# A change to a kernel

A Trainium2 kernel in Tile for eight cores. Each change is traced through the code before it is run; then its result is given, and at the end why.

## The inputs

From the reference program:

~~~python
kernel_name = 'mk_hybrid_d1_jaxref_r4_0cc6c8'
~~~

The reference program's inputs, by name, type and shape, before any split over the cores:

~~~text
L0_attn_a_hidden_states: bfloat16 [4, 1024, 512]
L0_attn_a_Wq: bfloat16 [512, 512]
L0_attn_a_Wk: bfloat16 [512, 512]
L0_attn_a_Wv: bfloat16 [512, 512]
L0_attn_a_Wo: bfloat16 [512, 512]
L0_attn_a_gamma: bfloat16 [32]
L0_attn_a_beta: bfloat16 [32]
L0_attn_b_Wqkv_w: bfloat16 [576, 512]
L0_attn_b_Wqkv_b: bfloat16 [576]
L0_attn_b_out_w: bfloat16 [512, 512]
L0_attn_b_out_b: bfloat16 [512]
L0_ffn_W_gate: bfloat16 [16, 512]
L0_ffn_W_qkv: bfloat16 [1536, 512]
~~~

## The kernel

This version passes the check below. Parts that the changes do not touch are left out, as marked.

~~~python
import math
import concourse.bass as bass
import concourse.tile as tile
from concourse import mybir
from concourse.kernels.custom_comms.operand import DstId, remote_transfer
from concourse.libnrt import PhysicalAddress, get_dma_mask_from_physical, logical_to_physical_core_id
BF = mybir.dt.bfloat16
F32 = mybir.dt.float32
U32 = mybir.dt.uint32
ALU = mybir.AluOpType
ACTF = mybir.ActivationFunctionType
POOL = mybir.EngineType.Pool
SP = mybir.EngineType.SP
B, T, C, H, D = 4, 1024, 512, 16, 32
NJ = 4
NT = 8
NEG = -1.0e30
SCALE = 1.0 / math.sqrt(D)
I32 = mybir.dt.int32
RZ_MIN, RZ_MAX = 1.0e-30, 1.0e18
def input_shard_spec():
    return {}
def _popcount(m):
    return bin(m).count("1")
def _recompute(tc, ins, out):
# ... lines 26 to 28 left out
    def pool(**kw):
        cm = tc.tile_pool(**kw)
        p = cm.__enter__()
        ctxs.append(cm)
        return p
# ... lines 34 to 38 left out
    V, A = nc.vector, nc.scalar
    ident = fc.tile([128, 128], BF, name="f_ident")
# ... lines 41 to 43 left out
    neg = fc.tile([128, 2 * T], F32, name="f_neg")
# ... lines 45 to 47 left out
    keep = fc.tile([128, 2 * T], BF, name="f_keep")
# ... lines 49 to 51 left out
    mhalf = fc.tile([128, H], F32, name="f_mhalf")
    nc.gpsimd.memset(mhalf[:], -0.5)
    iota = fc.tile([128, H], F32, name="f_iota")
    nc.gpsimd.iota(iota[:], pattern=[[1, H]], base=0, channel_multiplier=0, allow_small_or_imprecise_dtypes=True)
    def bcast(name, src, n):
        row = fc.tile([1, n], BF, name=name + "r")
        nc.sync.dma_start(out=row[:], in_=src.rearrange("(o d) -> o d", o=1))
        one = fc.tile([1, 128], BF, name=name + "1")
        V.memset(one[:], 1.0)
        t = fc.tile([128, n], F32, name=name)
        for c in range(0, n, 512):
            w = min(512, n - c)
            ps = pb.tile([128, 512], F32, name="f_ps", tag="p")
            nc.tensor.matmul(ps[:, 0:w], lhsT=one[:], rhs=row[:, c:c + w], start=True, stop=True)
            V.tensor_copy(out=t[:, c:c + w], in_=ps[:, 0:w])
        return t
# ... lines 68 to 71 left out
    def load_T(name, src, n):
        t = fc.tile([128, 4, n], BF, name=name)
        for o in range(0, n, 128):
            w = min(128, n - o)
            raw = fw.tile([128, C], BF, name="f_raw", tag="raw")
            nc.sync.dma_start(out=raw[0:w, :], in_=src[o:o + w, :])
            ps = pt.tile([128, 8, 128], BF, name="f_pt", tag="t")
            for c in range(4):
                nc.tensor.transpose(ps[:, c, 0:w], raw[0:w, 128 * c:128 * c + 128], ident[0:w, 0:w])
            V.tensor_copy(out=t[:, :, o:o + w], in_=ps[:, 0:4, 0:w])
        return t
    wqT, wkT, wvT, woT = (load_T("f_" + n, ins["L0_attn_a_" + n], C) for n in ("Wq", "Wk", "Wv", "Wo"))
# ... lines 84 to 87 left out
    X = fc.tile([128, 8, C], F32, name="f_X")
    QT = fc.tile([128, 4, T], BF, name="f_QT")
    KT = fc.tile([128, 4, T], BF, name="f_KT")
    VV = fc.tile([128, 8, C], BF, name="f_VV")
    def x_of(t):
        return X[:, bass.ds(t, 1), :].rearrange("p o c -> p (o c)")
    def transpose(dst, src, n):
        ps = pt.tile([128, 8, 128], BF, name="f_pt", tag="t")
        for c in range(n):
            nc.tensor.transpose(ps[:, c, :], src[:, 128 * c:128 * c + 128], ident[:])
        V.tensor_copy(out=dst, in_=ps[:, 0:n, :])
    def small(n, name, dt=F32):
        return fw.tile([128, n], dt, name="f_" + name, tag=name)
    def norm(x, out):
        st, mv, ve, rs, nb = small(6, "st"), small(2, "mv"), small(1, "ve"), small(1, "rs"), small(1, "nb")
        V.bn_stats(out=st[:], in_=x)
        V.bn_aggr(out=mv[:], in_=st[:])
        V.tensor_scalar(out=ve[:], in0=mv[:, 1:2], scalar1=1e-5, scalar2=None, op0=ALU.add)
        nc.gpsimd.tensor_tensor(out=rs[:], in0=ve[:], in1=mhalf[:, 0:1], op=ALU.pow)
        V.scalar_tensor_tensor(out=nb[:], in0=mv[:, 0:1], scalar=-1.0, in1=rs[:], op0=ALU.mult, op1=ALU.mult)
        V.tensor_scalar(out=out, in0=x, scalar1=rs[:, 0:1], scalar2=nb[:, 0:1], op0=ALU.mult, op1=ALU.add)
    def proj(xT, wT, c0, n):
        ps = pb.tile([128, 512], F32, name="f_ps", tag="p")
        for c in range(4):
            nc.tensor.matmul(ps[:, 0:n], lhsT=xT[:, c, :], rhs=wT[:, c, c0:c0 + n], start=(c == 0), stop=(c == 3))
        return ps
    def heads(ap):
        return ap.rearrange("p (h d) -> p h d", d=D)
    def over_d(ap):
        return ap[:].unsqueeze(2).broadcast_to([128, H, D])
    def feature_map(ps, scale):
        f, f2 = small(C, "f"), small(C, "f2")
        gb = gamma[:].unsqueeze(1).broadcast_to([128, H, D])
        bb = beta[:].unsqueeze(1).broadcast_to([128, H, D])
        V.tensor_tensor(out=heads(f[:]), in0=heads(ps[:, 0:C]), in1=gb, op=ALU.mult)
        V.tensor_tensor(out=heads(f[:]), in0=heads(f[:]), in1=bb, op=ALU.add)
        mu, va = small(H, "mu"), small(H, "va")
        V.tensor_reduce(out=mu[:], in_=heads(f[:]), axis=mybir.AxisListType.X, op=ALU.add)
        V.tensor_scalar(out=mu[:], in0=mu[:], scalar1=1.0 / D, scalar2=None, op0=ALU.mult)
        V.tensor_tensor(out=heads(f[:]), in0=heads(f[:]), in1=over_d(mu), op=ALU.subtract)
        V.tensor_tensor(out=f2[:], in0=f[:], in1=f[:], op=ALU.mult)
        V.tensor_reduce(out=va[:], in_=heads(f2[:]), axis=mybir.AxisListType.X, op=ALU.add)
        V.tensor_scalar(out=va[:], in0=va[:], scalar1=1.0 / D, scalar2=1e-5, op0=ALU.mult, op1=ALU.add)
        nc.gpsimd.tensor_tensor(out=va[:], in0=va[:], in1=mhalf[:], op=ALU.pow)
        V.tensor_scalar(out=va[:], in0=va[:], scalar1=scale, scalar2=None, op0=ALU.mult)
        o = small(C, "fm", BF)
        V.tensor_tensor(out=heads(o[:]), in0=heads(f[:]), in1=over_d(va), op=ALU.mult)
        return o
    def keys_shared(t, k32):
        k4 = small(128, "k4", BF)
        V.tensor_copy(out=k4[:].rearrange("p (r d) -> p r d", r=4), in_=k32.unsqueeze(1).broadcast_to([128, 4, D]))
        transpose(KT[:, 0:1, bass.ds(t * 128, 128)], k4, 1)
    def project(l, t):
        xn = small(C, "xn", BF)
        norm(x_of(t), xn[:])
        xT = fw.tile([128, 4, 128], BF, name="f_xT", tag="xT")
# ... lines 144 to 146 left out
        if l == 0:
            q = feature_map(proj(xT, wqT, 0, C), SCALE)
            transpose(KT[:, :, bass.ds(t * 128, 128)], feature_map(proj(xT, wkT, 0, C), 1.0), 4)
            V.tensor_copy(out=v_t, in_=proj(xT, wvT, 0, C)[:])
        elif l == 2:
            V.tensor_tensor(out=q[:], in0=proj(xT, wbT, 0, C)[:], in1=bqkv[:, 0:C], op=ALU.add)
            kv = small(2 * D, "kv")
            V.tensor_tensor(out=kv[:], in0=proj(xT, wbT, C, 2 * D)[:, 0:2 * D], in1=bqkv[:, C:C + 2 * D], op=ALU.add)
            keys_shared(t, kv[:, 0:D])
            V.tensor_copy(out=v_t[:, 0:D], in_=kv[:, D:2 * D])
        else:
# ... lines 158 to 162 left out
            V.tensor_copy(out=ixf[:], in_=ix[:, 0:1])
            V.tensor_scalar(out=nm[:], in0=mx[:, 0:1], scalar1=-1.0, scalar2=None, op0=ALU.mult)
            A.activation(out=eg[:], in_=lg[:], func=ACTF.Exp, bias=nm[:, 0:1], accum_out=sg[:])
            V.reciprocal(out=sg[:], in_=sg[:])
            V.tensor_scalar(out=ind[:], in0=iota[:], scalar1=ixf[:, 0:1], scalar2=None, op0=ALU.is_equal)
            V.tensor_copy(out=q[:], in_=proj(xT, wfT, 0, C)[:])
            f, s32 = small(C, "f"), small(D, "s32")
            for w in range(2):
                V.tensor_tensor(out=heads(f[:]), in0=heads(proj(xT, wfT, (1 + w) * C, C)[:]), in1=over_d(ind), op=ALU.mult)
                V.tensor_reduce(out=s32[:], in_=f[:].rearrange("p (h d) -> p d h", d=D), axis=mybir.AxisListType.X,
                                op=ALU.add)
                if w == 0:
                    keys_shared(t, s32[:])
                else:
                    V.tensor_scalar(out=v_t[:, 0:D], in0=s32[:], scalar1=sg[:, 0:1], scalar2=None, op0=ALU.mult)
        transpose(QT[:, :, bass.ds(t * 128, 128)], q, 4)
    def attend(l, t):
        ctx = small(C, "ctx", BF if l % 2 == 0 else F32)
        q_t = fw.tile([128, 4, 128], BF, name="f_qt", tag="qt")
        V.tensor_copy(out=q_t[:], in_=QT[:, :, bass.ds(t * 128, 128)])
        for h in range(H):
            r = slice(32 * (h % 4), 32 * (h % 4) + 32)
            S = pa.tile([128, T], F32, name="f_S", tag="S")
# ... lines 186 to 189 left out
            if l == 0:
                A.activation(out=P[:], in_=S[:], func=ACTF.Square)
                V.tensor_tensor(out=P[:], in0=P[:], in1=keep[:, bass.ds(T - 128 * t, T)], op=ALU.mult)
                V.tensor_reduce(out=z[:], in_=P[:], axis=mybir.AxisListType.X, op=ALU.add)
                V.tensor_scalar(out=z[:], in0=z[:], scalar1=1e-5, scalar2=None, op0=ALU.add)
            else:
                s, m = small(T, "s"), small(1, "m")
                V.scalar_tensor_tensor(out=s[:], in0=S[:], scalar=SCALE, in1=neg[:, bass.ds(T - 128 * t, T)],
                                       op0=ALU.mult, op1=ALU.add)
                V.tensor_reduce(out=m[:], in_=s[:], axis=mybir.AxisListType.X, op=ALU.max)
                V.tensor_scalar(out=m[:], in0=m[:], scalar1=-1.0, scalar2=None, op0=ALU.mult)
                A.activation(out=P[:], in_=s[:], func=ACTF.Exp, bias=m[:, 0:1], accum_out=z[:])
            V.reciprocal(out=z[:], in_=z[:])
            PT = fw.tile([128, 8, 128], BF, name="f_PT", tag="PT")
            transpose(PT[:], P, 8)
            ps = pb.tile([128, 512], F32, name="f_ps", tag="p")
            v0 = D * h if l == 0 else 0
            for k in range(8):
                nc.tensor.matmul(ps[:, 0:D], lhsT=PT[:, k, :], rhs=VV[:, k, v0:v0 + D], start=(k == 0), stop=(k == 7))
            V.tensor_scalar(out=ctx[:, D * h:D * h + D], in0=ps[:, 0:D], scalar1=z[:, 0:1], scalar2=None, op0=ALU.mult)
        x = x_of(t)
        if l % 2 == 0:
            cT = fw.tile([128, 4, 128], BF, name="f_cT", tag="xT")
            transpose(cT[:], ctx, 4)
            V.tensor_tensor(out=x, in0=proj(cT, woT if l == 0 else wboT, 0, C)[:], in1=x, op=ALU.add)
            if l == 2:
                V.tensor_tensor(out=x, in0=x, in1=bo[:], op=ALU.add)
        else:
            V.tensor_tensor(out=x, in0=x, in1=ctx[:], op=ALU.add)
    outf = out.rearrange("b t c -> (b t) c")
    with tc.For_i(0, B) as b:
        with tc.For_i(0, 8) as t:
            xb = small(C, "xb", BF)
            nc.sync.dma_start(out=xb[:], in_=hs[bass.ds(b * T + t * 128, 128), :])
            V.tensor_copy(out=x_of(t), in_=xb[:])
        for l in range(4):
            with tc.For_i(0, 8) as t:
                project(l, t)
            with tc.For_i(0, 8) as t:
                attend(l, t)
        with tc.For_i(0, 8) as t:
            xb = small(C, "xb", BF)
            V.tensor_copy(out=xb[:], in_=x_of(t))
            nc.sync.dma_start(out=outf[bass.ds(b * T + t * 128, 128), :], in_=xb[:])
    for cm in reversed(ctxs):
        cm.__exit__(None, None, None)
def kernel(tc: tile.TileContext, ins: dict, outs: list) -> None:
    nc = tc.nc
# ... lines 238 to 245 left out
    def pool(**kw):
        cm = tc.tile_pool(**kw)
        p = cm.__enter__()
        ctxs.append(cm)
        return p
    const = pool(name="const", bufs=1)
    big = pool(name="big", bufs=1)
    work = pool(name="work", bufs=2)
    small = pool(name="small", bufs=4)
    pp = pool(name="pp", bufs=7)
    ps_s = pool(name="ps_s", bufs=2, space=bass.MemoryType.PSUM)
    ps_o = pool(name="ps_o", bufs=2, space=bass.MemoryType.PSUM)
    ps_w = pool(name="ps_w", bufs=2, space=bass.MemoryType.PSUM)
    sp_pid = nc.sync.partition_id()
    sp_own = nc.sync.snap((sp_pid // 2) * T + sp_pid % 2)
    def rows(i0, n):
        return hs[bass.ds(sp_own + 2 * i0, n, step=2), :]
    def t4(name):
        return big.tile([128, 4, C], BF, name=name, tag="t4", bufs=1)
    def ld_w(eng, dst, src):
        eng.dma_start(out=dst[:], in_=src.rearrange("(o p) c -> p o c", p=128))
    xres = [big.tile([128, C], BF, name="xres%d" % j) for j in range(NJ)]
    wk = t4("wk")
    grow = const.tile([1, 3, 4, D], BF, name="grow")
    def ld_row4(eng, i, src):
        eng.dma_start(out=grow[:, i, :, :], in_=src.rearrange("(o d) -> o d", o=1).unsqueeze(1).broadcast_to([1, 4, D]))
    nc.sync.dma_start(out=xres[0][:], in_=rows(0, 128))
    ld_row4(nc.scalar, 0, gamma_d)
# ... lines 274 to 277 left out
    raw = big.tile([128, 4, C], BF, name="raw")
    def ld_raw(i, half, src, w0, grouped=False):
        for k in range(2) if grouped else (0,):
            n = 32 if grouped else 64
            first = sp_qrows + 128 * k if grouped else sp_rows + w0
            nc.sync.dma_start(out=raw[64 * half + n * k:64 * half + n * k + n, i, :], in_=src[bass.ds(first, n), :])
    ld_raw(3, 0, wv_d, 0)
    ld_raw(3, 1, wq_d, 0, True)
# ... lines 286 to 294 left out
    wg = big.tile([16, C], BF, name="wg")
    nc.sync.dma_start(out=wg[:], in_=wg_d[:, :])
    wbkv = big.tile([64, C], BF, name="wbkv")
    bqrow = const.tile([1, 4, 128], BF, name="bqrow")
    bvrow = const.tile([1, D], BF, name="bvrow")
    borow = const.tile([1, C], BF, name="borow")
# ... lines 301 to 307 left out
    ident = const.tile([128, 128], BF, name="ident")
# ... lines 309 to 312 left out
    qz = [big.tile([128, 4, 4, 128], BF, name="qz%d" % i) for i in range(5)]
    ones_row = const.tile([1, 128], BF, name="ones_row")
    nc.vector.memset(ones_row[:], 1.0)
    mhalf = const.tile([128, 8], F32, name="mhalf")
    nc.gpsimd.memset(mhalf[:], -0.5)
    masks = const.tile([128, 2, 2, 64], BF, name="masks")
    mask01 = const.tile([128, 2, 64], BF, name="mask01")
# ... lines 320 to 328 left out
    cen = const.tile([128, 128], BF, name="cen")
    cng = const.tile([128, 128], BF, name="cng")
    blk = const.tile([128, 4], BF, name="blk")
    vq_mat = const.tile([128, 128], BF, name="vq_mat")
# ... lines 333 to 335 left out
    nc.vector.tensor_scalar(out=cen[:].rearrange("p (g d) -> p g d", g=4),
                            in0=blk[:].unsqueeze(2).broadcast_to([128, 4, 32]),
                            scalar1=-1.0, scalar2=None, op0=ALU.mult)
    nc.vector.tensor_tensor(out=cen[:], in0=cen[:], in1=ident[:], op=ALU.add)
    nc.vector.tensor_copy(out=vq_mat[:, 0:64], in_=ident[:, 0:64])
    for i in range(2):
        nc.vector.memset(qz[i][:], 0.0)
    def column(dst, row):
        ps = ps_w.tile([128, 1], F32, name="ps_col", tag="w")
        nc.tensor.matmul(ps[:], lhsT=row, rhs=ones_row[:, 0:1], start=True, stop=True)
        nc.vector.tensor_copy(out=dst, in_=ps[:])
    def row4(i):
        return grow[:, i, :, :].rearrange("o r d -> o (r d)")
    gcolf = const.tile([128, 1], F32, name="gcolf")
    bcol = const.tile([128, 1], BF, name="bcol")
    bcolT = const.tile([128, 1], F32, name="bcolT")
    column(gcolf[:], row4(0))
    column(bcol[:], row4(1))
    cng_made = nc.vector.tensor_scalar(out=cng[:], in0=cen[:], scalar1=gcolf[:, 0:1], scalar2=None, op0=ALU.mult).ins
    nc.vector.tensor_copy(out=vq_mat[:, 64:128], in_=cng[:, 64:128])
    ps = ps_w.tile([128, 1], F32, name="ps_b", tag="w")
    nc.tensor.matmul(ps[:], lhsT=cen[:], rhs=bcol[:], start=True, stop=True)
    nc.vector.tensor_copy(out=bcolT[:], in_=ps[:])
    def by_group(dst):
        return dst.rearrange("p c (m g d) -> p c g m d", m=4, g=4)
    def transpose_w(dst, src, evac, grouped=False):
        for o0 in range(0, 4, 2):
            ps = ps_w.tile([128, 4, 2, 128], BF, name="ps_wt", tag="w")
            for o in range(2):
                for c in range(4):
                    nc.tensor.transpose(ps[:, c, o, :], src[:, o0 + o, c * 128:(c + 1) * 128], ident[:])
            if grouped:
                for o in range(2):
                    evac(by_group(dst)[:, :, o0 + o, :, :], ps[:, :, o, :].rearrange("p c (m d) -> p c m d", m=4))
            else:
                evac(dst[:, :, o0 * 128:(o0 + 2) * 128], ps[:].rearrange("p c o k -> p c (o k)"))
            yield
    def act_copy(o, i):
        nc.scalar.copy(out=o, in_=i)
    def dve_copy(o, i):
        mark["copy"] = nc.vector.tensor_copy(out=o, in_=i).ins
    def centred_weights(dst, src):
        for o0 in range(0, 4, 2):
            ps = ps_s.tile([128, 2, 4, 128], F32, name="ps_cw", tag="S")
            for o in range(2):
                for c in range(4):
                    nc.tensor.matmul(ps[:, o, c, :], lhsT=src[:, o0 + o, c * 128:(c + 1) * 128], rhs=cng[:],
                                     start=True, stop=True)
            for c in range(4):
                (act_copy, dve_copy)[c // 2](by_group(dst)[:, c, o0:o0 + 2, :, :],
                                             ps[:, :, c, :].rearrange("p g (m d) -> p g m d", m=4))
            yield
    mark = {}
    def layer_norm_T(x_ap, xT):
        st = small.tile([128, 2, 6], F32, name="st", tag="st")
        mv = small.tile([128, 2], F32, name="mv", tag="mv")
        rs = small.tile([128, 1], F32, name="rs", tag="rs")
        ve = small.tile([128, 1], F32, name="ve", tag="ve")
        nb = small.tile([128, 1], F32, name="nb", tag="nb")
        for i in range(2):
            nc.vector.bn_stats(out=st[:, i, :], in_=x_ap[:, 256 * i:256 * i + 256])
        nc.vector.bn_aggr(out=mv[:], in_=st[:].rearrange("p a s -> p (a s)"))
        nc.vector.tensor_scalar(out=ve[:], in0=mv[:, 1:2], scalar1=1e-5, scalar2=None, op0=ALU.add)
        mark["pow"] = nc.gpsimd.tensor_tensor(out=rs[:], in0=ve[:], in1=mhalf[:, 0:1], op=ALU.pow).ins
        yield
        nc.vector.scalar_tensor_tensor(out=nb[:], in0=mv[:, 0:1], scalar=-1.0, in1=rs[:], op0=ALU.mult, op1=ALU.mult)
        xn = work.tile([128, C], BF, name="xn", tag="xn", bufs=3)
        mark["xn"] = nc.vector.tensor_scalar(out=xn[:], in0=x_ap, scalar1=rs[:, 0:1], scalar2=nb[:, 0:1],
                                             op0=ALU.mult, op1=ALU.add).ins
        yield
        transpose_x(xT, xn, 0, 4)
        yield
    def transpose_x(dst, src, c0, n):
        ps = ps_w.tile([128, n, 128], BF, name="ps_xt%d" % n, tag="w")
        for c in range(n):
            nc.tensor.transpose(ps[:, c, :], src[:, (c0 + c) * 128:(c0 + c + 1) * 128], ident[:])
        nc.vector.tensor_copy(out=dst[:, c0:c0 + n, :], in_=ps[:])
    def new_xT():
        return work.tile([128, 4, 128], BF, name="xT", tag="xT", bufs=3)
    def new_qT(l, j):
        qTs[l, j] = work.tile([128, 4, 128], BF, name="qT", tag="qT", bufs=5)
        return qTs[l, j]
    def spread_q(l, j):
        for g in range(4):
            r = slice(32 * g, 32 * g + 32)
            mark["spread", l, j] = nc.vector.tensor_copy(out=qz[(l * NJ + j) % 5][r, g, :, :],
                                                         in_=qTs[l, j][r, :, :]).ins
    def proj_T(wT, xT):
        ps = ps_w.tile([128, 4, 128], F32, name="ps_pj", tag="w")
        for m in range(4):
            for c in range(4):
                nc.tensor.matmul(ps[:, m, :], lhsT=wT(c, m), rhs=xT[:, c, :],
                                 start=(c == 0), stop=(c == 3))
        return ps
    kT1 = [big.tile([128, 4, 4, 64], BF, name="kT1_%d" % j) for j in range(NJ)]
    V1 = [big.tile([128, 2, H, 33], BF, name="V1_%d" % j) for j in range(NJ)]
    kvT = [[big.tile([128, 4, 64], BF, name="kvT_%d_%d" % (l, j)) for j in range(NJ)] for l in range(1, 4)]
    Vx = [[big.tile([128, 2, 34], BF, name="Vx_%d_%d" % (l, j)) for j in range(NJ)] for l in range(1, 4)]
    G = [big.tile([128, 8, C + 2 * (j == 3)], BF, name="G_%d" % j) for j in range(NJ)]
    rz = const.tile([128, 3, NJ, H], F32, name="rz")
    good = const.tile([128, 3 * NJ * H], F32, name="good")
    good1 = const.tile([128, 9], F32, name="good1")
    ones_col = const.tile([128, 1], BF, name="ones_col")
    nc.gpsimd.memset(ones_col[:], 1.0)
    nc.gpsimd.memset(G[3][:, :, C:], 1.0)
    def judge(eng, dst, src):
        eng.tensor_scalar(out=dst, in0=src, scalar1=RZ_MIN, scalar2=None, op0=ALU.is_ge)
        eng.scalar_tensor_tensor(out=dst, in0=src, scalar=RZ_MAX, in1=dst, op0=ALU.is_le, op1=ALU.mult)
    def judge_rows(c):
        rzf = rz[:].rearrange("p l j h -> p (l j h)")
        n = 3 * NJ * H - 8
        if c == 0:
            judge(nc.vector, good[:, 0:n], rzf[:, 0:n])
            nc.vector.tensor_reduce(out=good1[:, 8:9], in_=good[:, 0:n], axis=mybir.AxisListType.X, op=ALU.min)
        else:
            judge(nc.vector, good1[:, 0:8], rzf[:, n:n + 8])
            nc.vector.tensor_reduce(out=G[3][:, 0, C:C + 1], in_=good1[:], axis=mybir.AxisListType.X, op=ALU.min)
# ... lines 453 to 457 left out
    mine = [big.tile([128, 4, 2, 64], BF, name="mine%d" % i) for i in range(4)]
    every = [big.tile([128, 8, 4, 2, 64], BF, name="every%d" % i) for i in range(4)]
    shared += [e[:] for e in every]
    def share_weights(cc, i):
        ps = ps_w.tile([128, 4, 128], F32 if i == 3 else BF, name="ps_sh", tag="w")
        for c in range(4):
            r = raw[:, i, c * 128:(c + 1) * 128]
            if i == 3:
                nc.tensor.matmul(ps[:, c, :], lhsT=r, rhs=vq_mat[:], start=True, stop=True)
            else:
                nc.tensor.transpose(ps[:, c, :], r, ident[:])
        (act_copy if i == 3 else dve_copy)(mine[i][:].rearrange("p c w k -> p c (w k)"), ps[:])
        sem = cc.sems[5 * NJ + 5 + i]
        cc.remote_dma_broadcast_einops(every[i][:].rearrange("p r c w k -> p r (c w k)"),
                                       mine[i][:].rearrange("p c w k -> p (c w k)"), remote_sem=sem,
                                       repeat="R p f -> S p R f")
        cc.wait_inc(sem, 16, acquire=[every[i][:]])
        yield
    def columns(wT):
        return lambda c, m: wT[:, c, m * 128:(m + 1) * 128]
    def lay_out(dst, i):
        for c in range(4):
            nc.gpsimd.tensor_copy(out=dst[:, c, :].rearrange("p (r k) -> p r k", r=8), in_=every[i][:, :, c, 0, :])
    def send_kv(cc, l, j, part=None):
        sem = cc.sems[(3 + part) * NJ + j if l == 0 else (l - 1) * NJ + j]
        n_inc = 0
        kk, vv = (kT1[j], V1[j][:].rearrange("p u h d -> p u (h d)")) if l == 0 else (kvT[l - 1][j], Vx[l - 1][j][:])
        pairs, acq = [], []
        if part != 1:
            for m in range(4) if l == 0 else (None,):
                kb = kk[:, m, :, :] if l == 0 else kk
                pairs += [(kb[:, 1, :], kb[:, 0, :]), (kb[:, 2, :], kb[:, 3, :])]
                acq.append(kb[:, 1:3, :])
        if part != 0:
            pairs += [(vv[64:128, 0, :], vv[0:64, 0, :]), (vv[0:64, 1, :], vv[64:128, 1, :])]
            acq += [vv[64:128, 0, :], vv[0:64, 1, :]]
        for arm in tc.SwitchCoreId([POOL], n=128):
            pa = arm.pa
            to = PhysicalAddress.from_phys(pa.phys ^ 1, node_id=arm.node_id_4)
            assert to.rid == pa.rid
            mask = get_dma_mask_from_physical(pa.phys, to.phys)
            engines = [e for e in range(16) if mask >> e & 1]
            k = min(len(pairs), len(engines))
            cut = [engines[i % k::k] for i in range(len(pairs))]
            n_inc = sum(len(es) for es in cut)
            cc.remote_dma_fused([
                remote_transfer(dst_ids=[DstId(rid=to.rid, pnc=to.pnc)], dma_engine_mask=sum(1 << e for e in es),
                                remote_sem=sem.sem, src=src, dst=dst) for es, (dst, src) in zip(cut, pairs)])
        cc.wait_inc(sem, n_inc, acquire=acq)
    wqT, wkT, wfqT, wbqT = (big.tile([128, 4, C], BF, name=n) for n in ("wqT", "wkT", "wfqT", "wbqT"))
    wgT = big.tile([128, 4, H], BF, name="wgT")
    wbkT = big.tile([128, 4, 4, D], BF, name="wbkT")
    wbvT = big.tile([128, 4, D], BF, name="wbvT")
    bk1 = const.tile([128, 1], F32, name="bk1")
    bq4 = const.tile([128, 4], F32, name="bq4")
    bo_bc = const.tile([128, C], BF, name="bo_bc")
    bv_bc = const.tile([128, D], F32, name="bv_bc")
    def prep_ffn():
        ps = ps_w.tile([128, 4, H], BF, name="ps_g", tag="w")
        for c in range(4):
            nc.tensor.transpose(ps[:, c, :], wg[:, c * 128:(c + 1) * 128], ident[0:16, 0:16])
        nc.vector.tensor_copy(out=wgT[:], in_=ps[:])
        lay_out(wfqT, 1)
        yield
    def prep_b():
        column(bk1[:], row4(2))
        for m in range(4):
            column(bq4[:, m:m + 1], bqrow[:, m, :])
        ps = ps_w.tile([128, C], F32, name="ps_bo", tag="w")
        nc.tensor.matmul(ps[:], lhsT=ones_row[:], rhs=borow[:], start=True, stop=True)
        nc.vector.tensor_copy(out=bo_bc[:], in_=ps[:])
        ps = ps_w.tile([128, D], F32, name="ps_bv", tag="w")
        nc.tensor.matmul(ps[:], lhsT=ones_row[:], rhs=bvrow[:], start=True, stop=True)
        nc.vector.tensor_copy(out=bv_bc[:], in_=ps[:])
        ps = ps_w.tile([128, 4, 64], BF, name="ps_kvt", tag="w")
        for c in range(4):
            nc.tensor.transpose(ps[:, c, :], wbkv[:, c * 128:(c + 1) * 128], ident[0:64, 0:64])
        kvt = work.tile([128, 4, 64], BF, name="kvt", tag="kg")
        nc.vector.tensor_copy(out=kvt[:], in_=ps[:])
        nc.gpsimd.tensor_copy(out=wbkT[:], in_=kvt[:, :, 0:32].unsqueeze(2).broadcast_to([128, 4, 4, 32]))
        nc.gpsimd.tensor_copy(out=wbvT[:], in_=kvt[:, :, 32:64])
        lay_out(wbqT, 2)
        yield
    epsq = const.tile([128, NJ, H], F32, name="epsq")
    def var_heads(sq):
        ps = ps_w.tile([128, H], F32, name="ps_var", tag="w")
        for m in range(4):
            nc.tensor.matmul(ps[:].rearrange("p (g m) -> p m g", m=4)[:, m, :], lhsT=sq[:, m, :], rhs=blk[:],
                             start=True, stop=True)
        return ps
    def pre_a(cc, j):
        xT = new_xT()
        yield from layer_norm_T(xres[j][:], xT)
        ps = proj_T(columns(wkT), xT)
        nc.vector.tensor_scalar(out=kT1[j][:, :, 0:4:3, :], in0=ps[:].rearrange("p m (u k) -> p m u k", u=2),
                                scalar1=bcolT[:, 0:1], scalar2=None, op0=ALU.add)
        sqk = work.tile([128, 4, 128], BF, name="sq", tag="sq")
        nc.scalar.activation(out=sqk[:], in_=ps[:], func=ACTF.Square, bias=bcolT[:, 0:1])
        send_kv(cc, 0, j, 0)
        yield
        ps_v = ps_w.tile([128, H, 32], F32, name="ps_v", tag="w")
        for c in range(4):
            nc.tensor.matmul(ps_v[:].rearrange("p h d -> p (h d)"), lhsT=xT[:, c, :], rhs=every[3][:, :, c, 0, :],
                             start=(c == 0), stop=(c == 3))
        ps = var_heads(sqk)
        rk2 = small.tile([128, H], F32, name="rk2", tag="rk2")
        nc.vector.tensor_scalar(out=rk2[:], in0=ps[:], scalar1=1e-5, scalar2=None, op0=ALU.add)
        nc.vector.reciprocal(out=rk2[:], in_=rk2[:])
        yield
        for u in range(2):
            r = slice(64 * u, 64 * u + 64)
            nc.vector.tensor_tensor(out=V1[j][r, u, :, 0:32], in0=ps_v[r, :, :],
                                    in1=rk2[r, :].unsqueeze(2).broadcast_to([64, H, 32]), op=ALU.mult)
            nc.vector.tensor_copy(out=V1[j][r, u, :, 32], in_=rk2[r, :])
        yield
        send_kv(cc, 0, j, 1)
        ps = proj_T(columns(wqT), xT)
        qT = new_qT(0, j)
        nc.vector.tensor_scalar(out=qT[:], in0=ps[:], scalar1=bcolT[:, 0:1], scalar2=None, op0=ALU.add)
        spread_q(0, j)
        sqq = work.tile([128, 4, 128], BF, name="sq", tag="sq")
        nc.scalar.activation(out=sqq[:], in_=ps[:], func=ACTF.Square, bias=bcolT[:, 0:1])
        yield
        ps = var_heads(sqq)
        nc.vector.tensor_scalar(out=epsq[:, j, :], in0=ps[:], scalar1=1e-5, scalar2=3.2e-4, op0=ALU.add, op1=ALU.mult)
        yield
    def pre_ffn(cc, l, j, x):
        xT = new_xT()
        yield from layer_norm_T(x[:], xT)
        ps = ps_w.tile([128, H], F32, name="ps_gate", tag="w")
        for c in range(4):
            nc.tensor.matmul(ps[:], lhsT=xT[:, c, :], rhs=wgT[:, c, :], start=(c == 0), stop=(c == 3))
        lg = small.tile([128, H], F32, name="lg", tag="lg")
        nc.vector.tensor_copy(out=lg[:], in_=ps[:])
        mx = small.tile([128, 8], F32, name="mx", tag="mx")
        nc.vector.max(out=mx[:], in_=lg[:])
        ix = small.tile([128, 8], U32, name="ix", tag="ix")
        nc.vector.max_index(out=ix[:], in_max=mx[:], in_values=lg[:])
        nmx = small.tile([128, 1], F32, name="nmx", tag="nmx")
        nc.vector.tensor_scalar(out=nmx[:], in0=mx[:, 0:1], scalar1=-1.0, scalar2=None, op0=ALU.mult)
        eg = small.tile([128, H], F32, name="eg", tag="eg")
        sg = small.tile([128, 1], F32, name="sg", tag="sg")
        nc.scalar.activation(out=eg[:], in_=lg[:], func=ACTF.Exp, bias=nmx[:, 0:1], accum_out=sg[:])
        ixf = small.tile([128, 1], F32, name="ixf", tag="ixf")
        nc.vector.tensor_copy(out=ixf[:], in_=ix[:, 0:1])
        ind = small.tile([128, 2, H], F32, name="ind", tag="ind")
        nc.vector.tensor_scalar(out=ind[:, 0, :], in0=iota16[:], scalar1=ixf[:, 0:1], scalar2=None, op0=ALU.is_equal)
        yield
        nc.vector.reciprocal(out=sg[:], in_=sg[:])
        nc.vector.tensor_scalar(out=ind[:, 1, :], in0=ind[:, 0, :], scalar1=sg[:, 0:1], scalar2=None, op0=ALU.mult)
        kvm = work.tile([128, 2, H, D], BF, name="kvm", tag="kvm")
        for w in range(2):
            ps = ps_w.tile([128, H, D], F32, name="ps_kv", tag="w")
            for c in range(4):
                nc.tensor.matmul(ps[:].rearrange("p h d -> p (h d)"), lhsT=xT[:, c, :],
                                 rhs=every[1 - w][:, :, c, 1 - w, :], start=(c == 0), stop=(c == 3))
            nc.vector.tensor_tensor(out=kvm[:, w, :, :], in0=ps[:],
                                    in1=ind[:, w, :].unsqueeze(2).broadcast_to([128, H, D]), op=ALU.mult)
            yield
        ps = ps_w.tile([128, 128], F32, name="ps_ks", tag="w")
        for m in range(4):
            nc.tensor.matmul(ps[:], lhsT=kvm[:, 0, 4 * m:4 * m + 4, :].rearrange("p h d -> p (h d)"), rhs=ident[:],
                             start=(m == 0), stop=(m == 3))
        kg = work.tile([128, 128], BF, name="kg", tag="kg")
        nc.vector.tensor_copy(out=kg[:], in_=ps[:])
        ps = ps_w.tile([128, D], F32, name="ps_vs", tag="w")
        for h in range(H):
            nc.tensor.matmul(ps[:], lhsT=ident[:], rhs=kvm[:, 1, h, :], start=(h == 0), stop=(h == H - 1))
        for u in range(2):
            r = slice(64 * u, 64 * u + 64)
            nc.vector.tensor_copy(out=Vx[l - 1][j][r, u, 0:32], in_=ps[r, :])
        yield
        ps = ps_w.tile([128, 2, 64], F32, name="ps_ks2", tag="w")
        nc.tensor.matmul(ps[:].rearrange("p u k -> p (u k)"), lhsT=rep[:], rhs=kg[:], start=True, stop=True)
        nc.vector.tensor_copy(out=kvT[l - 1][j][:, 0:4:3, :], in_=ps[:])
        send_kv(cc, l, j)
        yield
        ps = proj_T(columns(wfqT), xT)
        qT = new_qT(l, j)
        nc.vector.tensor_copy(out=qT[:], in_=ps[:])
        spread_q(l, j)
        yield
    def pre_b(cc, l, j, x):
        xT = new_xT()
        yield from layer_norm_T(x[:], xT)
        ps = ps_w.tile([128, 2, 64], F32, name="ps_bk", tag="w")
        for c in range(4):
            nc.tensor.matmul(ps[:].rearrange("p u k -> p (u k)"), lhsT=wbkT[:, c, :, :].rearrange("p r d -> p (r d)"),
                             rhs=xT[:, c, :], start=(c == 0), stop=(c == 3))
        nc.vector.tensor_scalar(out=kvT[l - 1][j][:, 0:4:3, :], in0=ps[:], scalar1=bk1[:, 0:1], scalar2=None,
                                op0=ALU.add)
        ps = ps_w.tile([128, D], F32, name="ps_bv", tag="w")
        for c in range(4):
            nc.tensor.matmul(ps[:], lhsT=xT[:, c, :], rhs=wbvT[:, c, :], start=(c == 0), stop=(c == 3))
        for u in range(2):
            r = slice(64 * u, 64 * u + 64)
            nc.vector.tensor_tensor(out=Vx[l - 1][j][r, u, 0:32], in0=ps[r, :], in1=bv_bc[r, :], op=ALU.add)
        send_kv(cc, l, j)
        yield
        nc.gpsimd.tensor_tensor(out=x[:], in0=x[:], in1=bo_bc[:], op=ALU.add)
        ps = proj_T(columns(wbqT), xT)
        qT = new_qT(l, j)
        nc.vector.tensor_tensor(out=qT[:], in0=ps[:], in1=bq4[:].unsqueeze(2).broadcast_to([128, 4, 128]), op=ALU.add)
        spread_q(l, j)
        yield
    def key_tiles(j):
        r = [(2 * j, 0, True), (2 * j + 1, 64, True)] + [(t, 0, False) for t in range(1, 2 * j)]
        return [(0, 0, False)] + r if j else r
    seq = []
    for l in range(4):
# ... lines 668 to 674 left out
    xf = [big.tile([128, C], F32, name="x_%d" % j) for j in range(NJ)]
    ctxt = {}
    def scores(n):
# ... lines 678 to 680 left out
        S = ps_s.tile([128, 2, 4, 128], F32, name="S", tag="S")
# ... lines 682 to 686 left out
        P = pp.tile([128, 2, 4, 128], BF, name="P", tag="P")
        Sv, Pv = S[:, :, :, q0:128], P[:, :, :, q0:128]
        if l > 0:
            nc.scalar.activation(out=Pv, in_=Sv, func=ACTF.Exp, scale=SCALE)
        else:
            nc.scalar.activation(out=Pv, in_=Sv, func=ACTF.Square)
        if masked:
            Pm = P[:, :, :, q0:q0 + 64].rearrange("p m g q -> p (m g) q")
# ... lines 695 to 697 left out
    def values(n):
        l, j, c, t, q0, masked, first, last = seq[n]
        P = Ps.pop(n)
        if first:
            Os[l, j, c] = ps_o.tile([128, 8, 33], F32, name="o", tag="o")
        O = Os[l, j, c]
        for s in range(8):
            h = 8 * c + s
            v = V1[t // 2][:, t % 2, h, :] if l == 0 else Vx[l - 1][t // 2][:, t % 2, 0:33]
            nc.tensor.matmul(O[q0:128, s, :], lhsT=P[:, s // 4, s % 4, q0:128], rhs=v,
                             start=(first and s == 0), stop=(last and s == 7), skip_group_check=True)
    def normalise(l, j, c):
        O = Os.pop((l, j, c))
        if l == 0:
            z = small.tile([128, 8], F32, name="z", tag="z")[:]
            nc.vector.tensor_tensor(out=z, in0=O[:, :, 32], in1=epsq[:, j, 8 * c:8 * c + 8], op=ALU.add)
            nc.vector.reciprocal(out=z, in_=z)
        else:
# ... lines 716 to 718 left out
        if l % 2 == 0:
            if c == 0:
                ctxt[l, j] = work.tile([128, C], BF, name="ctx", tag="ctx")
            dst = ctxt[l, j][:, cols]
        else:
            y = work.tile([128, 256], F32, name="y", tag="y")
# ... lines 725 to 727 left out
        if l % 2 == 1:
            out_ap = G[j][:, 0, cols] if l == 3 else xf[j][:, cols]
            (nc.vector if l == 3 else nc.gpsimd).tensor_tensor(out=out_ap, in0=xf[j][:, cols], in1=y[:], op=ALU.add)
    cTs = {}
    def ctx_half(l, j, c):
        if c == 0:
            cTs[l, j] = work.tile([128, 4, 128], BF, name="cT", tag="cT")
        transpose_x(cTs[l, j], ctxt[l, j], 2 * c, 2)
        yield
    def out_proj(l, j):
        cT = cTs[l, j]
        ps = ps_w.tile([128, C], F32, name="ps_op", tag="w")
        w = every[0 if l == 0 else 2]
        for c in range(4):
            nc.tensor.matmul(ps[:], lhsT=cT[:, c, :], rhs=w[:, :, c, 1, :], start=(c == 0), stop=(c == 3))
        nc.vector.tensor_tensor(out=xf[j][:], in0=ps[:], in1=xres[j][:] if l == 0 else xf[j][:], op=ALU.add)
        yield
    def finish_out(cc, k, j, c0, c1):
        e1 = c1 + 2 * (j == 3 and c1 == C)
        sem = cc.sems[5 * NJ + k]
        outv = out.rearrange("b (j q p2) c -> j q b p2 c", j=NJ, p2=2)
        for arm in tc.SwitchCoreId([POOL, SP], n=512):
            lg = arm.logical
            chip = lg - lg % 8
            rank0 = PhysicalAddress.from_phys(
                logical_to_physical_core_id(chip, arm.node_id_4, trn_type="TRN2"), node_id=arm.node_id_4)
            r = lg % 8
            if r == 0:
                n = 0
                for q in range(1, 8):
                    ph = logical_to_physical_core_id(chip + q, arm.node_id_4, trn_type="TRN2")
                    n += _popcount(get_dma_mask_from_physical(ph, rank0.phys))
                cc.wait_inc(sem, n, acquire=[G[j][:, 1:8, c0:e1]])
                for p2 in range(2):
                    nc.sync.dma_start(out=outv[j, :, :, p2, c0:c1], in_=G[j][:, p2:8:2, c0:c1])
            else:
                cc.remote_dma(G[j][:, r, c0:e1], G[j][:, 0, c0:e1], remote_sem=sem, pid=rank0.pnc,
                              routing_id=rank0.rid, dma_engine_mask=get_dma_mask_from_physical(arm.pa.phys, rank0.phys))
    rep = const.tile([128, 128], BF, name="rep")
    iota16 = const.tile([128, H], F32, name="iota16")
    def late_constants():
        for i in range(2, 5):
            for g in range(4):
                nc.gpsimd.memset(qz[i][:, g, :, :], 0.0)
        for k in range(1, 4):
            nc.gpsimd.tensor_tensor(out=rep[:, 0:32], in0=rep[:, 0:32] if k > 1 else ident[:, 0:32],
                                    in1=ident[:, 32 * k:32 * k + 32], op=ALU.add)
        for g in range(1, 4):
            nc.gpsimd.tensor_copy(out=rep[:, 32 * g:32 * g + 32], in_=rep[:, 0:32])
        nc.gpsimd.iota(iota16[:], pattern=[[1, H]], base=0, channel_multiplier=0, allow_small_or_imprecise_dtypes=True)
        for l in range(3):
            for j in range(NJ):
                for u in range(2):
                    nc.gpsimd.memset(Vx[l][j][64 * u:64 * u + 64, u, 32:34], 1.0)
    bg = []
    def push(key, *gens):
        def chain():
            for g in gens:
                yield from g
        bg.append((key, chain()))
    def zipped(*gens):
        gens = list(gens)
        while gens:
            for g in list(gens):
                try:
                    next(g)
                    yield
                except StopIteration:
                    gens.remove(g)
    def step():
        if not bg:
            return False
        try:
            next(bg[0][1])
        except StopIteration:
            bg.pop(0)
            return step()
        return True
    def ensure(key):
        while any(k == key for k, _ in bg):
            try:
                next(bg[0][1])
            except StopIteration:
                bg.pop(0)
    with tc.collective(replica_groups=[list(range(8))], shared_outs=shared, sems=5 * NJ + 9) as cc:
        def drain(*gens):
            gens = list(gens)
            while gens:
                for g in list(gens):
                    try:
                        next(g)
                    except StopIteration:
                        gens.remove(g)
        p0, p1 = pre_a(cc, 0), pre_a(cc, 1)
        p2, p3 = pre_a(cc, 2), pre_a(cc, 3)
        h0, h1 = share_weights(cc, 0), share_weights(cc, 1)
        gk, h3 = centred_weights(wkT[:], wk), share_weights(cc, 3)
        def lay_out_q():
            for i, copy in enumerate((act_copy, dve_copy)):
                copy(wqT[:, 2 * i:2 * i + 2, :].rearrange("p c (r k) -> p c r k", r=8),
                     every[3][:, :, 2 * i:2 * i + 2, 1, :].rearrange("p r c k -> p c r k"))
            yield
        hq = lay_out_q()
        order = [p0, h3, p0, gk, p0, gk, p1, p0, hq, p0, p1, p0, p1, p0, p1, p0, h0, h1, p1, p1, p1, p1]
        with tc.issue_after(cng_made):
            next(p0)
        order = order[1:]
        with tc.manual_schedule(engines={mybir.EngineType.PE, mybir.EngineType.DVE}):
            for g in order:
                next(g)
        with tc.issue_after(mark["pow"]):
            late_constants()
        with tc.issue_after(mark["spread", 0, 0]):
            next(p2)
            next(p3)
        drain(p0, p1, h0, h1, h3, hq, gk)
        push((0, 3), zipped(p2, p3))
        push("ffn", share_weights(cc, 2), prep_ffn())
        def done(l, j, c):
            normalise(l, j, c)
            if l % 2 == 0:
                gens = [ctx_half(l, j, c)]
                if c == 1:
                    gens.append(out_proj(l, j))
            else:
                gens = []
            if l == 3:
                if j < 3:
                    if c == 1:
                        finish_out(cc, j, j, 0, C)
                else:
                    judge_rows(c)
                    finish_out(cc, 3 + c, 3, 256 * c, 256 * c + 256)
                return
            if c == 1:
                gens.append(pre_b(cc, l + 1, j, xf[j]) if l == 1 else pre_ffn(cc, l + 1, j, xf[j]))
                push((l + 1, j), *gens)
            elif gens:
                push(None, *gens)
            if (l, j, c) == (0, 3, 1):
                push("b", prep_b())
        N = len(seq)
        LAG = 3
# ... lines 871 to 883 left out
    ps = ps_w.tile([1, 8], F32, name="ps_good", tag="w")
    nc.tensor.matmul(ps[:], lhsT=ones_col[:], rhs=G[3][:, :, C], start=True, stop=True)
    n_good = const.tile([1, 1], F32, name="n_good")
    n_good_i = const.tile([1, 1], I32, name="n_good_i")
# ... lines 888 to 890 left out
    for cm in reversed(ctxs):
        cm.__exit__(None, None, None)
    with tc.If(rows_good < 128):
        _recompute(tc, ins, out)
~~~

## The check

Each version is built for the chip and then run in the instruction-level simulator with its race detector on. The run must end, and the outputs must be finite and agree with the reference within bounds. A version can fail by a data race, a semaphore race, a deadlock, NaN or inf, wrong values, a read of memory that it has not written, or a refusal by the build. The simulator fills memory that was never written with NaN and refuses most reads of bytes that still belong to an earlier tile. Tile gives a tile its slot at its first write; tiles of one tag take their slots in the order in which the code first writes them, while other ready work may be reordered; a deadlock over slots is found when the kernel is built.

## Change 1, to the kernel above

~~~diff
--- before.py
+++ after.py
@@ -376,14 +376,14 @@
         mark["copy"] = nc.vector.tensor_copy(out=o, in_=i).ins
     def centred_weights(dst, src):
         for o0 in range(0, 4, 2):
-            ps = ps_s.tile([128, 2, 4, 128], F32, name="ps_cw", tag="S")
-            for o in range(2):
-                for c in range(4):
-                    nc.tensor.matmul(ps[:, o, c, :], lhsT=src[:, o0 + o, c * 128:(c + 1) * 128], rhs=cng[:],
+            ps = ps_s.tile([128, 4, 2, 128], F32, name="ps_cw", tag="S")
+            for c in range(4):
+                for o in range(2):
+                    nc.tensor.matmul(ps[:, c, o, :], lhsT=src[:, o0 + o, c * 128:(c + 1) * 128], rhs=cng[:],
                                      start=True, stop=True)
             for c in range(4):
                 (act_copy, dve_copy)[c // 2](by_group(dst)[:, c, o0:o0 + 2, :, :],
-                                             ps[:, :, c, :].rearrange("p g (m d) -> p g m d", m=4))
+                                             ps[:, c, :, :].rearrange("p g (m d) -> p g m d", m=4))
             yield
     mark = {}
     def layer_norm_T(x_ap, xT):
@@ -551,19 +551,34 @@
         ps = proj_T(columns(wkT), xT)
         nc.vector.tensor_scalar(out=kT1[j][:, :, 0:4:3, :], in0=ps[:].rearrange("p m (u k) -> p m u k", u=2),
                                 scalar1=bcolT[:, 0:1], scalar2=None, op0=ALU.add)
-        sqk = work.tile([128, 4, 128], BF, name="sq", tag="sq")
+        sqk = work.tile([128, 4, 128], BF, name="sq", tag="sq", bufs=4)
         nc.scalar.activation(out=sqk[:], in_=ps[:], func=ACTF.Square, bias=bcolT[:, 0:1])
         send_kv(cc, 0, j, 0)
         yield
-        ps_v = ps_w.tile([128, H, 32], F32, name="ps_v", tag="w")
-        for c in range(4):
-            nc.tensor.matmul(ps_v[:].rearrange("p h d -> p (h d)"), lhsT=xT[:, c, :], rhs=every[3][:, :, c, 0, :],
-                             start=(c == 0), stop=(c == 3))
+        def values_of(ps_v):
+            for c in range(4):
+                nc.tensor.matmul(ps_v.rearrange("p h d -> p (h d)"), lhsT=xT[:, c, :], rhs=every[3][:, :, c, 0, :],
+                                 start=(c == 0), stop=(c == 3))
+            return ps_v
+        if j == 0:
+            ps_v = values_of(ps_s.tile([128, 2, H, 32], F32, name="ps_v", tag="S")[:, 0, :, :])
+        ps = proj_T(columns(wqT), xT)
+        qT = new_qT(0, j)
+        if j == 0:
+            nc.scalar.activation(out=qT[:], in_=ps[:], func=ACTF.Identity, bias=bcolT[:, 0:1])
+        else:
+            nc.vector.tensor_scalar(out=qT[:], in0=ps[:], scalar1=bcolT[:, 0:1], scalar2=None, op0=ALU.add)
+        spread_q(0, j)
+        sqq = work.tile([128, 4, 128], BF, name="sq", tag="sq", bufs=4)
+        nc.scalar.activation(out=sqq[:], in_=ps[:], func=ACTF.Square, bias=bcolT[:, 0:1])
+        yield
         ps = var_heads(sqk)
         rk2 = small.tile([128, H], F32, name="rk2", tag="rk2")
         nc.vector.tensor_scalar(out=rk2[:], in0=ps[:], scalar1=1e-5, scalar2=None, op0=ALU.add)
         nc.vector.reciprocal(out=rk2[:], in_=rk2[:])
-        yield
+        if j > 0:
+            yield
+            ps_v = values_of(ps_w.tile([128, H, 32], F32, name="ps_v", tag="w")[:])
         for u in range(2):
             r = slice(64 * u, 64 * u + 64)
             nc.vector.tensor_tensor(out=V1[j][r, u, :, 0:32], in0=ps_v[r, :, :],
@@ -571,13 +586,6 @@
             nc.vector.tensor_copy(out=V1[j][r, u, :, 32], in_=rk2[r, :])
         yield
         send_kv(cc, 0, j, 1)
-        ps = proj_T(columns(wqT), xT)
-        qT = new_qT(0, j)
-        nc.vector.tensor_scalar(out=qT[:], in0=ps[:], scalar1=bcolT[:, 0:1], scalar2=None, op0=ALU.add)
-        spread_q(0, j)
-        sqq = work.tile([128, 4, 128], BF, name="sq", tag="sq")
-        nc.scalar.activation(out=sqq[:], in_=ps[:], func=ACTF.Square, bias=bcolT[:, 0:1])
-        yield
         ps = var_heads(sqq)
         nc.vector.tensor_scalar(out=epsq[:, j, :], in0=ps[:], scalar1=1e-5, scalar2=3.2e-4, op0=ALU.add, op1=ALU.mult)
         yield
@@ -765,10 +773,11 @@
                               routing_id=rank0.rid, dma_engine_mask=get_dma_mask_from_physical(arm.pa.phys, rank0.phys))
     rep = const.tile([128, 128], BF, name="rep")
     iota16 = const.tile([128, H], F32, name="iota16")
-    def late_constants():
-        for i in range(2, 5):
+    def late_zeros(*which):
+        for i in which:
             for g in range(4):
                 nc.gpsimd.memset(qz[i][:, g, :, :], 0.0)
+    def late_constants():
         for k in range(1, 4):
             nc.gpsimd.tensor_tensor(out=rep[:, 0:32], in0=rep[:, 0:32] if k > 1 else ident[:, 0:32],
                                     in1=ident[:, 32 * k:32 * k + 32], op=ALU.add)
@@ -828,18 +837,22 @@
                      every[3][:, :, 2 * i:2 * i + 2, 1, :].rearrange("p r c k -> p c r k"))
             yield
         hq = lay_out_q()
-        order = [p0, h3, p0, gk, p0, gk, p1, p0, hq, p0, p1, p0, p1, p0, p1, p0, h0, h1, p1, p1, p1, p1]
+        order = [p0, h3, p0, gk, p0, gk, p1, p0, hq, p0, p1, p0, p1, p0, p1, h0, h1, p1, p1, p1, p1]
         with tc.issue_after(cng_made):
             next(p0)
+        pow0 = mark["pow"]
         order = order[1:]
         with tc.manual_schedule(engines={mybir.EngineType.PE, mybir.EngineType.DVE}):
             for g in order:
                 next(g)
-        with tc.issue_after(mark["pow"]):
-            late_constants()
+        with tc.issue_after(pow0):
+            late_zeros(2, 3)
         with tc.issue_after(mark["spread", 0, 0]):
             next(p2)
             next(p3)
+        with tc.issue_after(mark["pow"]):
+            late_zeros(4)
+            late_constants()
         drain(p0, p1, h0, h1, h3, hq, gk)
         push((0, 3), zipped(p2, p3))
         push("ffn", share_weights(cc, 2), prep_ffn())
~~~

### Trace

1. The hunks, in order.
 - `centred_weights`: tile `ps_cw` (tag "S") changes from [2,4,128] to [4,2,128], with c outermost. Matmul outputs and evacuation slices follow.
 - `pre_a`, upper part: tag "sq" gets bufs=4. `values_of` is a helper. For j=0, `ps_v` comes from `ps_s` tag "S". The q projection, `qT`, `spread_q` and `sqq` move ahead of `var_heads(sqk)`. For j=0, `qT` is written by ScalarE.
 - `pre_a`, after `send_kv(cc, 0, j, 1)`: the old q block is removed.
 - `late_zeros` is split from `late_constants`; it touches `qz[2..4]`.
 - Order list: one `p0` fewer, `pow0` saved, zeros and constants reordered around p2/p3.

2. `ps_cw` banks. One c takes 2·128·4 = 1024 B, so c=0,1 fill bank 0 and c=2,3 fill bank 1. `(act_copy, dve_copy)[c // 2]` gives ScalarE c=0,1 and VectorE c=2,3, so each bank has one reader. Shapes: `by_group(dst)[:, c, o0:o0+2, :, :]` is [128,2,4,32], and `ps[:, c, :, :]` rearranged is [128,2,4,32] with g=o. Each matmul is a complete group (start and stop both True), so clearing bits in the shared bank disturbs no partial sum; the Trainium skill's PSUM page says `first_mm` clears bits and not data. Values are unchanged.

3. Does the yield count still match `order`? For j=0, `pre_a` yields three times in `layer_norm_T`, then after `send_kv(...,0)`, after `sqq`, after V1 and after `epsq`: seven. `p0` appears seven times, the first run under `issue_after(cng_made)`. For j=1 there is the extra yield before `values_of`: eight, and `p1` appears 1+3+4 = 8 times. Both generators finish their work inside the list; `drain` then only meets StopIteration.

4. Are the inputs of the moved q block written first? The sequence is p0(1), h3, p0(2), gk, p0(3), gk, p1(1), p0(4), hq, p0(5). The two gk steps write all of `wkT` (o0=0,2) before p0(4) reads it. hq writes c 0:2 and 2:4 of `wqT` before p0(5) runs `proj_T(columns(wqT), xT)`. `every[3]` is acquired by h3's `wait_inc` before `values_of` and hq read it. `bcolT` is written at set-up. For p1, p2 and p3, hq is already traced. No read precedes its writer.

5. Slots of tag "S", bufs=2, two banks each (four of eight). First writes: cw o0=0, cw o0=2, then `ps_v` of p0. The third needs the first released, which happens after its four copies, all traced before p0(5). `[128, 2, H, 32]` F32 is 4096 B, like the other S tiles; `[:, 0, :, :]` is 2048 B, exactly one bank, so the matmul output stays in one bank. The unused half is never read. `ps_v` is last read in p0(6), before `scores` asks for tag "S" in the main loop. The manual PE and DVE order has no instruction waiting for a later one here.

6. Tag "w", bufs=2, in manual order: p0(4) k projection, p0(5) q projection, p0(6) `ps_var`, p1(3) `ps_xt4`, p0(7) `ps_var`. Each is evacuated within its own step, by VectorE or ScalarE; moving `ps_v` off "w" removes a long hold. For j>0, `ps_v` in "w" is filled and read by V1 in one step. No cycle.

7. Tag "sq": could live tiles exceed slots? p0 writes sqk(4), sqq(5), read in steps 6 and 7. p1's sqk comes at p1(4), after p0(7). In `zipped(p2, p3)` the first writes run p2 sqk, p3 sqk, p2 sqq, p3 sqq before p2 reads its sqk: four live, four slots. With two this would stick; with bufs=4 it closes. `xT` (bufs=3) has at most p2 and p3 live up to the delayed `values_of`. `rk2` has four slots and at most two live. `qT` has five slots for four layer-0 tiles.

8. Engine legality of the new activation. `nc.scalar.activation(out=qT[:], in_=ps[:], func=ACTF.Identity, bias=bcolT[:, 0:1])` reads PSUM F32, writes SBUF BF, and takes a [128,1] F32 bias: func(scale·x+bias) equals the former add. The following Square reads the same bank on ScalarE too. For j>0 VectorE and ScalarE both read `ps`; the two readers share a bank, and Tile's bank tracking serializes two engines on one bank, so no collision. `spread_q` on VectorE depends on ScalarE's `qT` through a tracked tile.

9. `qz` and late constants. Indices `(l * NJ + j) % 5`: p0→0, p1→1, p2→2, p3→3, (1,0)→4. `late_zeros(2, 3)` is traced before p2 and p3 reach `spread_q`; `late_zeros(4)` before any layer-1 push. WAW tracking orders the memset before the copy. `pow0` is p0's pow, since p1(1) overwrites the mark only later. The second block's `mark["pow"]` is p3's pow, on GpSimd. That pow needs p3's statistics, held behind `spread` (0,0), which needs hq and thus h3's broadcast. h3 needs neither `late_constants` nor `qz[4]`, so the edge closes no cycle. `rep`, `iota16` and the `Vx` ones are first read in layer 1, traced later. The memsets cover u=0 on partitions 0:64 and u=1 on 64:128; peers write the opposite halves, so the later memset meets no remote write.

10. Semaphores. `send_kv` parts 0 and 1 keep indices `(3 + part) * NJ + j`, pairs and counts. V1 is written in step 6 and sent in step 7, so the data precede the send. The removed block held no semaphore wait.

11. Space. Growth is 2·1024 B in "sq". placeholder About 5 KiB remains; left-out tiles cannot be counted, so this stays a small residual doubt rather than a fault.

12. Forecast. No step reaches a failure. The riskiest new access is `ps_v` of p0 in an "S" slot, held from p0(5) to p0(6); the two cw copies traced before it and V1's read before `scores` close it. The four live "sq" tiles are closed by bufs=4. The change should pass, with space the only doubt.

Verdict before the run: it passes the check (chance of passing: 87 in 100).

### Result

The version passed the check.

## Why change 1 passed

A near version deadlocked:

~~~text
concourse.bass_interp.DeadlockException: Deadlock detected!
Tile ps_v_1576 (needed by I-1577, InstMatmult from kernel.py::563) is waiting for a slot of tag 'w' of pool 'ps_w' (bufs=2); all of that tag's slots are held by ps_pj_1551, ps_v_1546.
Tile sq_1574 (needed by I-1575, InstActivation from kernel.py::573) is waiting for a slot of tag 'sq' (without tag= or offset=, a tile's tag is its name) of pool 'work' (bufs=2); all of that tag's slots are held by sq_1240, sq_1390.
[cut]
~~~

From that version to this one:

~~~diff
--- before.py
+++ after.py
@@ -552,15 +552,15 @@
         nc.vector.tensor_scalar(out=kT1[j][:, :, 0:4:3, :], in0=ps[:].rearrange("p m (u k) -> p m u k", u=2),
                                 scalar1=bcolT[:, 0:1], scalar2=None, op0=ALU.add)
-        sqk = work.tile([128, 4, 128], BF, name="sq", tag="sq")
+        sqk = work.tile([128, 4, 128], BF, name="sq", tag="sq", bufs=4)
         nc.scalar.activation(out=sqk[:], in_=ps[:], func=ACTF.Square, bias=bcolT[:, 0:1])
         send_kv(cc, 0, j, 0)
         yield
+        def values_of(ps_v):
+            for c in range(4):
+                nc.tensor.matmul(ps_v.rearrange("p h d -> p (h d)"), lhsT=xT[:, c, :], rhs=every[3][:, :, c, 0, :],
+                                 start=(c == 0), stop=(c == 3))
+            return ps_v
         if j == 0:
-            ps_v = ps_s.tile([128, 2, H, 32], F32, name="ps_v", tag="S")[:, 0, :, :]
-        else:
-            ps_v = ps_w.tile([128, H, 32], F32, name="ps_v", tag="w")[:]
-        for c in range(4):
-            nc.tensor.matmul(ps_v.rearrange("p h d -> p (h d)"), lhsT=xT[:, c, :], rhs=every[3][:, :, c, 0, :],
-                             start=(c == 0), stop=(c == 3))
+            ps_v = values_of(ps_s.tile([128, 2, H, 32], F32, name="ps_v", tag="S")[:, 0, :, :])
         ps = proj_T(columns(wqT), xT)
         qT = new_qT(0, j)
@@ -570,5 +570,5 @@
             nc.vector.tensor_scalar(out=qT[:], in0=ps[:], scalar1=bcolT[:, 0:1], scalar2=None, op0=ALU.add)
         spread_q(0, j)
-        sqq = work.tile([128, 4, 128], BF, name="sq", tag="sq")
+        sqq = work.tile([128, 4, 128], BF, name="sq", tag="sq", bufs=4)
         nc.scalar.activation(out=sqq[:], in_=ps[:], func=ACTF.Square, bias=bcolT[:, 0:1])
         yield
@@ -577,4 +577,7 @@
         nc.vector.tensor_scalar(out=rk2[:], in0=ps[:], scalar1=1e-5, scalar2=None, op0=ALU.add)
         nc.vector.reciprocal(out=rk2[:], in_=rk2[:])
+        if j > 0:
+            yield
+            ps_v = values_of(ps_w.tile([128, H, 32], F32, name="ps_v", tag="w")[:])
         for u in range(2):
             r = slice(64 * u, 64 * u + 64)
@@ -835,5 +838,5 @@
             yield
         hq = lay_out_q()
-        order = [p0, h3, p0, gk, p0, gk, p1, p0, hq, p0, p1, p0, p1, p0, p1, h0, h1, p1, p1, p1]
+        order = [p0, h3, p0, gk, p0, gk, p1, p0, hq, p0, p1, p0, p1, p0, p1, h0, h1, p1, p1, p1, p1]
         with tc.issue_after(cng_made):
             next(p0)
~~~

The riskiest place is the zipped pair `push((0, 3), zipped(p2, p3))`, where both generators advance in turn and their tiles are live together.

Tag "sq": `sqq` is now written before `var_heads(sqk)` reads `sqk`, so p2 and p3 write four tiles before the first is released. `bufs=4` on both `sq` tiles gives each a slot. The near version kept `bufs=2`, and its message says so: `sq_1574` waits while `sq_1240` and `sq_1390` hold all slots.

Tag "w": the near version wrote `ps_v` for j>0 before `proj_T(columns(wqT), xT)` and held it over a yield until V1 read it. The message shows `ps_v_1576` waiting while `ps_pj_1551` and `ps_v_1546` hold both slots. `ps_v_1546` likely belongs to p2, and `ps_pj_1551` likely waits for its reader, the Square that needs `sq_1574`. Here `values_of(ps_w.tile(...))` stands after `rk2`, in the same step as the V1 reads, so no `ps_v` keeps a "w" slot over a yield. The extra yield is matched by a fourth trailing `p1` in `order`.

The deciding rule, that a tile waits until a slot of its tag is free, is in the message; the counts come from the code.

On a chip. No chip run of this version is shown, and a pass in the simulator leaves that open.

The trace in hindsight. Step 7 decided it: four live "sq" tiles against four slots. Step 6 closed the "w" half with "is filled and read by V1 in one step".

Step 6 is false in "p0(4) k projection, p0(5) q projection, p0(6) `ps_var`, p1(3) `ps_xt4`" as the tag's sequence: `p0(3)` writes its own `ps_xt4`, `h3` writes `ps_sh`, and p1's `transpose_x` is its third step, which `order` places after `p0(6)`; the list is therefore incomplete, though its order stands.

Step 10's "V1 is written in step 6 and sent in step 7" holds for j=0 only: with the extra yield, j>0 writes V1 in step 7 and sends it in step 8, so the data still precede the send.

The space doubt of step 11, which rested on left-out tiles, is settled: the build accepted it.

To carry over. When a projection moves ahead of the read of an earlier tile in generators that run interleaved, count the live tiles of each tag over all generators at every yield, and where a tag of PSUM tiles has no slot to spare, keep the tile's writes and last read within one step or move it to another tag, as `ps_v` here.
